# A change to a kernel

A Trainium2 kernel in raw Bass. Each change is traced through the code before it is run; then its result is given, and at the end why.

## The inputs

From the reference program:

~~~python
kernel_name = 'mk_seq_preln_d2_jaxref_r8_9f8cfd'
~~~

The reference program's inputs, by name, type and shape:

~~~text
L0_attn_x: float32 [4, 512, 256]
L0_attn_q_kernel: float32 [16, 256, 128]
L0_attn_kv_kernel: float32 [2, 8, 256, 128]
L0_attn_out_kernel: float32 [16, 128, 256]
L0_attn_q_norm_scale: float32 [128]
L0_attn_k_norm_scale: float32 [128]
L0_ffn_gate_w: float32 [16, 256]
L0_ffn_w1: float32 [16, 352, 256]
L0_ffn_w2: float32 [16, 256, 176]
L0_ffn_shared_w1: float32 [704, 256]
L0_ffn_shared_w2: float32 [256, 352]
L1_attn_Wq: float32 [256, 256]
L1_attn_Wk: float32 [256, 256]
L1_attn_Wv: float32 [256, 256]
L1_attn_Wo: float32 [256, 256]
L1_attn_bo: float32 [256]
L1_ffn_w1: float32 [1024, 256]
L1_ffn_b1: float32 [1024]
L1_ffn_w2: float32 [256, 1024]
L1_ffn_b2: float32 [256]
~~~

## The kernel

This version passes the check below. Parts that the changes do not touch are left out, as marked.

~~~python
from contextlib import ExitStack
import concourse.bass as bass
from concourse import mybir
F32 = mybir.dt.float32
F32R = mybir.dt.float32r
BF16 = mybir.dt.bfloat16
ALU = mybir.AluOpType
ACT = mybir.ActivationFunctionType
AX = mybir.AxisListType
I32 = mybir.dt.int32
P = 128
BATCHES, SEQ, D = 4, 512, 256
TT = SEQ // P
KT = D // P
NTILES = BATCHES * TT
LN_EPS = 1e-5
HEADS0, KV0, HD0 = 16, 8, 128
RMS_EPS = 1e-6
ATTN_SCALE0 = 0.08838834764831845
GROUPS = KV0
STEPS = GROUPS * TT
OLDER_STEPS = STEPS - GROUPS
K_RING, V_RING, PROB_RING, PART_RING = 2 * GROUPS, 4 * GROUPS, 4, 4
LAST_LAG = 10
CHUNKS, STAGES = GROUPS + 4, 3
EXPERTS, INTER, TOP_K, SHARED = 16, 176, 6, 352
FEATS = EXPERTS * INTER + SHARED
FT = -(-FEATS // P)
ROUTE, ROUTED = 17, 16
SHARED_TILES = SHARED // P
WEIGHTED = FT - SHARED_TILES
C_RING = 3
SG_RING = 3
PIECE = 32
HEADS1, HD1 = 16, 16
PAIRS = HEADS1 // 2
HEADS_T = P // HD1
PAIRS_T = HEADS_T // 2
VW = 32
MAX_ROW = 48
STACK_RING = 4
COPIES = ((0, 0, 1), (0, 1, 0))
STACK_ROWS, HEAD_ROWS = 3 * HD1, 64
STACKED = 2 * 16
KEPT_COPIES = 2 * 3 * 16
S1_RING = 3
SCALE1 = 0.25
RAW_USES, FIRST_USES, LAST_USES = 8, 4, 6
DFF = 1024
HT = DFF // P
H_RING = 3
QUANT_EPS = 1e-8
def build(nc, dram, out):
    with ExitStack() as ctx:
        def sem(name):
            return ctx.enter_context(nc.semaphore(name))
        def sb(name, shape, dt=F32, where=None):
            return (where or ctx).enter_context(nc.sbuf_tensor(name, shape, dt))
        ps = ctx.enter_context(nc.psum_tensor("ps", [P, 8, 512], F32))
# ... lines 60 to 62 left out
        xnT = [sb(f"xnT_{part}", [P, KT, SEQ], F32R) for part in ("hi", "lo")]
# ... lines 64 to 72 left out
        part_a = ExitStack()
        wqkv = [sb(f"wqkv_{part}", [P, GROUPS, KT, 4 * P], F32R, part_a) for part in ("hi", "lo")]
        wo = [sb(f"wo0_{part}", [P, HEADS0, D], F32R, part_a) for part in ("hi", "lo")]
        ident_b = sb("ident_b", [P, P], BF16, part_a)
        idle = sb("idle", [P, 1], where=part_a)
        causal = sb("causal", [P, 2, P], BF16, part_a)
        older = sb("older", [P, 2, P], I32, part_a)
        qks = sb("qks", [P, 3, P], where=part_a)
        cos3 = sb("cos3", [P, TT, 3, P], where=part_a)
        sin3 = sb("sin3", [P, TT, 3, P], where=part_a)
        v0 = sb("v0", [P, V_RING, P], where=part_a)
        ssum = sb("ssum", [P, 2, 3], where=part_a)
        msq = sb("msq", [P, 2, 3], where=part_a)
        rms = sb("rms", [P, 2, 3], where=part_a)
        qkT = sb("qkT", [P, K_RING, 3, P], where=part_a)
        nmax = sb("nmax", [P, 2, 2], where=part_a)
        psums = sb("psums", [P, 2, 2], where=part_a)
        rsums = sb("rsums", [P, 2, 2], where=part_a)
        prob = yT[:].rearrange("p a (b h f) -> p (a b) h f", b=2, h=2)
        probT = sb("probT", [P, 2, 2, P], where=part_a)
        parted = sb("parted", [P, PART_RING, 2, 2, P], where=part_a)
        enc = [sb(f"enc_{part}", [P, 2, 2 * P], F32R, part_a) for part in ("hi", "lo")]
        rope1 = sb("rope1", [P, 2, 3 * P], where=part_a)
        rope2 = sb("rope2", [P, 2, 3 * P], where=part_a)
        qkn = sb("qkn", [P, 2, 3 * P], where=part_a)
        cos_in, sin_in = (yT[:, i, :].rearrange("p (t f) -> p t f", t=TT) for i in range(2))
        sq = rope2
# ... lines 100 to 102 left out
        w1moe = [sb(f"w1moe_{part}", [P, FT, KT, 2, P], F32R, part_b) for part in ("hi", "lo")]
        w2moe = [sb(f"w2moe_{part}", [P, FT, D], F32R, part_b) for part in ("hi", "lo")]
        gate = [sb(f"gate_{part}", [P, KT, EXPERTS], F32R, part_b) for part in ("hi", "lo")]
# ... lines 106 to 123 left out
        moe_act = [sb(f"moe_act_{part}", [P, 2, SEQ], F32R, part_b) for part in ("hi", "lo")]
        part_b.close()
        part_c = ExitStack()
        wqk1 = [sb(f"wqk1_{part}", [P, KT, 2 * D], F32R, part_c) for part in ("hi", "lo")]
        wqk1_in = sb("wqk1_in", [P, KT * 2 * D], where=part_c)
        wv1 = [sb(f"wv1_{part}", [P, KT, D], F32R, part_c) for part in ("hi", "lo")]
# ... lines 130 to 138 left out
        xnT1 = [sb(f"xnT1_{part}", [P, KT, SEQ], F32R, part_c) for part in ("hi", "lo")]
# ... lines 140 to 145 left out
        qk1 = [sb(f"qk1_{part}", [P, 2, 2, SEQ], F32R, part_c) for part in ("hi", "lo")]
# ... lines 147 to 160 left out
        hact2 = [sb(f"hact_{part}", [P, H_RING, SEQ], F32R, part_d) for part in ("hi", "lo")]
# ... lines 162 to 181 left out
        out_stored = sem("out_stored")
        half_set = sem("half_set")
        ln_stats, ln_aggr, ln_var = sem("ln_stats"), sem("ln_aggr"), sem("ln_var")
        ln_rstd, xn_ready = sem("ln_rstd"), sem("xn_ready")
        xn_turned, xnT_high, xnT_ready = sem("xn_turned"), sem("xnT_high"), sem("xnT_ready")
        scales_ready, tables0_ready, tables_ready = sem("scales_ready"), sem("tables0_ready"), sem("tables_ready")
        tile_stats, tile_aggr, tile_var = sem("tile_stats"), sem("tile_aggr"), sem("tile_var")
        tile_rstd, tile_normed, tile_turned = sem("tile_rstd"), sem("tile_normed"), sem("tile_turned")
        tile_high, tile_ready = sem("tile_high"), sem("tile_ready")
        projected, squared, v0_kept = sem("projected"), sem("squared"), sem("v0_kept")
        summed, meaned, rms_ready = sem("summed"), sem("meaned"), sem("rms_ready")
        roped, rotated, qk_normed = sem("roped"), sem("rotated"), sem("qk_normed")
        qk_turned, qkT_ready = sem("qk_turned"), sem("qkT_ready")
        scored, merged, max_ready, prob_ready = sem("scored"), sem("merged"), sem("max_ready"), sem("prob_ready")
        inv_ready = sem("inv_ready")
        normed = sem("normed")
        prob_turned, probT_ready, probT_parted = sem("prob_turned"), sem("probT_ready"), sem("probT_parted")
        attended, enc_high, enc_split = sem("attended"), sem("enc_high"), sem("enc_split")
        heads_used, out0_added = sem("heads_used"), sem("out0_added")
        logits_ready, route_step = sem("logits_ready"), sem("route_step")
        comb_turned, comb_step = sem("comb_turned"), sem("comb_step")
        gate_exp = sem("gate_exp")
        gu_ready, silu_ready, gated_ready = sem("gu_ready"), sem("silu_ready"), sem("gated_ready")
        weighted = sem("weighted")
        act_high, act_ready, y_used = sem("act_high"), sem("act_ready"), sem("y_used")
# ... lines 207 to 224 left out
        def wait(eng, s, value):
            if not (isinstance(value, int) and value <= 0):
                eng.wait_ge(s, value)
        def alone(m):
            return m % STEPS < GROUPS
        def with_older(m):
            return m // STEPS * OLDER_STEPS + max(m % STEPS - GROUPS + 1, 0)
# ... lines 232 to 234 left out
        def slot_age(j):
            age = 1
            while sg_slot(j - age) != sg_slot(j):
                age += 1
            return age
        def owners(m):
            owner = [EXPERTS if f < SHARED else min((f - SHARED) // INTER, EXPERTS - 1) for f in range(m * P, m * P + P)]
            starts = [f for f in range(P) if f == 0 or owner[f] != owner[f - 1]]
            return [(owner[f], f, end) for f, end in zip(starts, starts[1:] + [P])]
        c_slot = lambda m: (m - SHARED_TILES) % C_RING
        def c_count(m):
            return 16 * sum(len(owners(i)) for i in range(SHARED_TILES, m + 1) if c_slot(i) == c_slot(m))
        C_COUNTS = [max(c_count(m) for m in range(SHARED_TILES, FT) if c_slot(m) == s) for s in range(C_RING)]
        def c_last(b, m):
            before = [i for i in range(SHARED_TILES, FT) if c_slot(i) == c_slot(m)]
            at = before.index(m)
            return b * WEIGHTED + before[at - 1] - SHARED_TILES + 1 if at else (b - 1) * WEIGHTED + before[-1] - SHARED_TILES + 1
        def s1_slot(p):
            return 1 if p % (2 * TT * PAIRS) == 2 * TT * PAIRS - 1 else p % (2 * TT * PAIRS) % S1_RING
        def s1_age(p):
            age = 1
            while s1_slot(p - age) != s1_slot(p):
                age += 1
            return age
        def raw_before(b):
            if isinstance(b, int) and b in (0, BATCHES):
                return -2 if b == 0 else FIRST_USES + RAW_USES * (BATCHES - 2) + LAST_USES
            return b * RAW_USES - (RAW_USES - FIRST_USES)
        MLP_AFTER = {2: (0,), 3: (1, 2, 3, 4, 5, 6, 7, 8)}
# ... lines 264 to 268 left out
        def _(sp):
            sp.dma_start(ident[:], dram["c_ident"]).then_inc(consts_loaded, 16)
            sp.dma_start(x_res[:, 0, :], dram["x"][0, 0:P]).then_inc(x_loaded[0], 16)
            def load_chunk(j):
                if j >= STAGES + GROUPS:
                    sp.wait_ge(wo_split, j - STAGES - GROUPS + 1)
                elif j >= STAGES:
                    sp.wait_ge(wqkv_split, j - STAGES + 1)
                src = dram["wqkv"][:, j] if j < GROUPS else dram["wo0"][:, 4 * (j - GROUPS):4 * (j - GROUPS) + 4, :]
                sp.dma_start(stage[:, j % STAGES, :], src.rearrange("p c f -> p (c f)")).then_inc(chunk_loaded[j % STAGES], 16)
            load_chunk(0)
            load_chunk(1)
            sp.dma_start(qks[:, 0:2, :], dram["qs"].unsqueeze(0).unsqueeze(0).to_broadcast((P, 2, P))
                         ).then_inc(tables_loaded, 16)
            sp.dma_start(qks[:, 2, :], dram["ks"].unsqueeze(0).to_broadcast((P, P))).then_inc(tables_loaded, 16)
            sp.dma_start(cos_in, dram["c_cos"]).then_inc(tables_loaded, 16)
            sp.dma_start(sin_in, dram["c_sin"]).then_inc(tables_loaded, 16)
            sp.dma_start(older[:], dram["c_older"]).then_inc(older_loaded, 16)
            for j in range(2, STAGES):
                load_chunk(j)
# ... lines 289 to 300 left out
            def keep_comb(b):
                sp.wait_ge(route_step, b * ROUTE + (3 + ROUTE))
                sp.dma_start(comb_rows[b], cT[0:EXPERTS + 1, :]).then_inc(comb_kept, 16)
                sp.wait_ge(comb_kept, 16 * (b + 1))
            def spread_rows(b, m):
                if b >= 1 or m >= SHARED_TILES + C_RING:
                    sp.wait_ge(weighted, c_last(b, m))
                for row, first, end in owners(m):
                    sp.dma_start(c_rows[first:end, c_slot(m), :],
                                 comb_rows[b, row].unsqueeze(0).to_broadcast((end - first, SEQ))
                                 ).then_inc(c_loaded[c_slot(m)], 16)
            def keep_copies(b, tile):
                if b >= 1:
                    for s in range(STACK_RING):
                        sp.wait_ge(stacked[s], STACKED * (2 * (b - 1) + tile + 1))
                for which in range(2):
                    if b == 0:
                        sp.wait_ge(qk1_split, 2 * tile + which + 1)
                    else:
                        sp.wait_ge(raw_used, (raw_before(b) if tile else raw_before(b - 1) + 4) + which + 1)
                    for copy, part in enumerate(COPIES[which]):
                        sp.dma_start(copies[tile, which, :, copy * HD1:(copy + 1) * HD1, :],
                                     qk1[part][:, tile, which, :].bitcast(F32)).then_inc(copies_kept[tile], 16)
            def stack_pair(b, n):
                k = b * PAIRS + n
                if n % PAIRS_T == 0:
                    sp.wait_ge(copies_kept[n // PAIRS_T], KEPT_COPIES * (b + 1))
                if k >= STACK_RING:
                    sp.wait_ge(st_ready, (k - STACK_RING + 1) * 2 * TT)
                for which, dst in enumerate((qst, kst)):
                    h = n % PAIRS_T * 2
                    sp.dma_start(dst[:, n % STACK_RING, :].bitcast(F32),
                                 copies[n // PAIRS_T, which, h:h + 2].rearrange("h r f -> (h r) f")
                                 ).then_inc(stacked[n % STACK_RING], 16)
# ... lines 335 to 380 left out
        def _(pool):
# ... lines 382 to 386 left out
            def rstd(i):
                pool.wait_ge(ln_var, i + 1)
                nc.gpsimd.tensor_tensor(ln_rs[:], ln_ve[:], minus_half[:, 0:TT], ALU.pow).then_inc(ln_rstd, 1)
            def tile_rms(b, t):
                pool.wait_ge(tile_var, b * TT + t + 1)
                nc.gpsimd.tensor_tensor(ln_rs[:, t % TT:t % TT + 1], ln_ve[:, t % TT:t % TT + 1], minus_half[:, 0:1], ALU.pow
                                        ).then_inc(tile_rstd, 1)
            def split_wo(j):
                pool.wait_ge(chunk_high, j + 1)
                c = 4 * (j - GROUPS)
                nc.gpsimd.tensor_tensor(wo[1][:, c:c + 4, :].rearrange("p h f -> p (h f)"), stage[:, j % STAGES, :],
                                        wo[0][:, c:c + 4, :].rearrange("p h f -> p (h f)"), ALU.subtract).then_inc(wo_split, 1)
# ... lines 399 to 424 left out
            def tables(t):
                h2 = HD0 // 2
                three = lambda table, half: table[:, t:t + 1, half].to_broadcast((P, 3, half.stop - half.start))
                nc.gpsimd.tensor_tensor(cos3[:, t], three(cos_in, slice(0, HD0)), qks[:], ALU.mult).then_inc(tables_ready, 1)
                nc.gpsimd.tensor_tensor(sin3[:, t, :, 0:h2], three(sin_in, slice(0, h2)), qks[:, :, h2:HD0], ALU.mult
                                        ).then_inc(tables_ready, 1)
                nc.gpsimd.tensor_tensor(sin3[:, t, :, h2:HD0], three(sin_in, slice(h2, HD0)), qks[:, :, 0:h2], ALU.mult
                                        ).then_inc(tables_ready, 1)
# ... lines 433 to 452 left out
            def add_bias(b):
                xs = x_res[:, b * TT:(b + 1) * TT, :]
                nc.gpsimd.tensor_tensor(xs, xs, bo1[:].unsqueeze(1).to_broadcast((P, TT, D)), ALU.add
                                        ).then_inc(bias_added, 1)
# ... lines 457 to 467 left out
            def norm_apply(i, b):
                pool.wait_ge(xn_turned, i * KT + 1)
                pool.wait_ge(ln_rstd, i + 1)
                for t in range(TT):
                    nc.gpsimd.tensor_scalar(xn[:, t, :], x_res[:, b * TT + t, :], bn_mv[:, t, 0:1], ln_rs[:, t:t + 1],
                                            ALU.subtract, ALU.mult).then_inc(xn_ready, 1)
            def low_part(b, off, parts, high, highs):
                pool.wait_ge(raw_kept, raw_before(b) + off + 1)
                pool.wait_ge(high, highs)
                nc.gpsimd.tensor_tensor(parts[1], raw[:, off % 2, :], parts[0], ALU.subtract).then_inc(raw_used, 1)
            def low_tile(b, off, batch, tile, which):
                low_part(b, off, [x[:, tile, which, :] for x in qk1], qk1_high, batch * 4 + 2 * tile + which + 1)
            def add_out(b, off, half):
                pool.wait_ge(raw_kept, raw_before(b) + off + 1)
                xs = x_res[:, (b - 1) * TT + 2 * half:(b - 1) * TT + 2 * half + 2, :].rearrange("p t d -> p (t d)")
                nc.gpsimd.tensor_tensor(xs, raw[:, off % 2, :], xs, ALU.add).then_inc(raw_used, 1)
# ... lines 484 to 508 left out
        def _(dve):
            V = nc.vector
            def x_tile(b, t):
                return x_res[:, bass.ds(b * TT + t, 1), :].rearrange("p a d -> p (a d)")
            def norm_stats(i, b, tiles=range(TT)):
                for t in tiles:
                    V.bn_stats(bn_st[:, t, :], x_tile(b, t)).then_inc(ln_stats, 1)
                if TT - 1 in tiles:
                    dve.wait_ge(ln_stats, i * TT + TT)
                    V.memset(spare[:, 0:1], 0.0)
                    for t in range(TT):
                        V.bn_aggr(bn_mv[:, t, :], bn_st[:, t, :]).then_inc(ln_aggr, 1)
                    dve.wait_ge(ln_aggr, i * TT + TT)
                    V.tensor_scalar(ln_ve[:], bn_mv[:, :, 1], LN_EPS, None, ALU.add).then_inc(ln_var, 1)
            def norm_apply(i, b, tiles=range(TT)):
                if 0 in tiles:
                    dve.wait_ge(ln_rstd, i + 1)
                    dve.wait_ge(xn_turned, i * KT + 1)
                for t in tiles:
                    V.tensor_scalar(xn[:, t, :], x_tile(b, t), bn_mv[:, t, 0:1], ln_rs[:, t:t + 1],
                                    ALU.subtract, ALU.mult).then_inc(xn_ready, 1)
            def split_xnT(i):
                for c in range(KT):
                    dve.wait_ge(xnT_high, i * KT + c + 1)
                    V.tensor_tensor(xnT[1][:, c, :], ps[:, c, :], xnT[0][:, c, :], ALU.subtract
                                    ).then_inc(xnT_ready, 1)
            V.memset(spare[:, 0:1], 0.0).then_inc(xn_turned, 1)
            def tile_stats_of(b, t):
                i = t % TT
                V.bn_stats(bn_st[:, i, :], x_tile(b, t)).then_inc(tile_stats, 1)
                dve.wait_ge(tile_stats, b * TT + t + 1)
                V.memset(spare[:, 0:1], 0.0)
                V.bn_aggr(bn_mv[:, i, :], bn_st[:, i, :]).then_inc(tile_aggr, 1)
                dve.wait_ge(tile_aggr, b * TT + t + 1)
                V.tensor_scalar(ln_ve[:, i:i + 1], bn_mv[:, i, 1:2], LN_EPS, None, ALU.add).then_inc(tile_var, 1)
            def tile_apply(b, t):
                i = t % TT
                dve.wait_ge(tile_rstd, b * TT + t + 1)
                V.tensor_scalar(xn[:, i, :], x_tile(b, t), bn_mv[:, i, 0:1], ln_rs[:, i:i + 1],
                                ALU.subtract, ALU.mult).then_inc(tile_normed, 1)
            def tile_low(b, t):
                at = slice(t % TT * P, (t % TT + 1) * P)
                dve.wait_ge(tile_high, b * TT + t + 1)
                V.tensor_tensor(xnT[1][:, :, at], ps[:, 2, 0:D].rearrange("p (c f) -> p c f", c=KT), xnT[0][:, :, at],
                                ALU.subtract).then_inc(tile_ready, 1)
            dve.wait_ge(x_loaded[0], 16)
            tile_stats_of(0, 0)
            tile_apply(0, 0)
            tile_low(0, 0)
            def split_wqkv(g):
                dve.wait_ge(chunk_high, g + 1)
                V.tensor_tensor(wqkv[1][:, g].rearrange("p c f -> p (c f)"), stage[:, g % STAGES, :],
                                wqkv[0][:, g].rearrange("p c f -> p (c f)"), ALU.subtract).then_inc(wqkv_split, 1)
            split_wqkv(0)
            dve.wait_ge(tables_loaded, 4 * 16)
            V.tensor_scalar(qks[:, 0:2, :], qks[:, 0:2, :], ATTN_SCALE0 * HD0 ** 0.5, None, ALU.mult
                            ).then_inc(scales_ready, 1)
            V.tensor_scalar(qks[:, 2, :], qks[:, 2, :], HD0 ** 0.5, None, ALU.mult).then_inc(scales_ready, 1)
            dve.wait_ge(scales_ready, 2)
            H2 = HD0 // 2
            def turned_in(table, half):
                return table[:, 0:1, half].to_broadcast((P, 3, H2))
# ... lines 571 to 574 left out
            V.tensor_tensor(sin3[:, 0, :, H2:HD0], turned_in(sin_in, slice(H2, HD0)), qks[:, :, 0:H2], ALU.mult
                            ).then_inc(tables0_ready, 1)
            split_wqkv(1)
            dve.wait_ge(tables0_ready, 3)
            def attention_step(b, n, new, old, following):
                k0, t, g = b * STEPS, n // GROUPS, n % GROUPS
                valid = lambda m: new if m >= 0 else old
                m = n - 6
                if valid(m):
                    k, s = k0 + m, m % 2
                    dve.wait_ge(prob_ready, k + 1)
                    V.reciprocal(rsums[:, s, :], psums[:, s, :]).then_inc(inv_ready, 1)
                m = n - 4
                if valid(m):
                    k, s = k0 + m, m % 2
                    bank = ps[:, 3 + s, :].rearrange("p (h a f) -> p h a f", h=2, a=2)
                    dve.wait_ge(scored, k + 1)
                    if not alone(m):
                        V.memset(spare[:, 1:2], 0.0)
                        V.copy_predicated(bank[:, :, 1, :], older[:], bank[:, :, 0, :]).then_inc(merged, 1)
                m = n - 6
                if valid(m):
                    k, s = k0 + m, m % 2
                    dve.wait_ge(inv_ready, k + 1)
                    V.tensor_tensor(prob[:, m % PROB_RING], prob[:, m % PROB_RING],
                                    rsums[:, s, :].unsqueeze(2).to_broadcast((P, 2, P)), ALU.mult).then_inc(normed, 1)
                m = n - 9
                if valid(m):
                    k, s = k0 + m, m % 2
                    dve.wait_ge(enc_high, k + 1)
                    V.tensor_tensor(enc[1][:, s, :], ps[:, 6, 0:2 * P], enc[0][:, s, :], ALU.subtract
                                    ).then_inc(enc_split, 1)
                m = n - 4
                if valid(m):
                    k, s = k0 + m, m % 2
                    bank = ps[:, 3 + s, :].rearrange("p (h a f) -> p h a f", h=2, a=2)
                    if not alone(m):
                        dve.wait_ge(merged, b * OLDER_STEPS + with_older(m))
                    V.tensor_reduce(nmax[:, s, :], bank[:, :, 1, :], AX.X, ALU.max, negate=True).then_inc(max_ready, 1)
                m = n - 1
                if valid(m):
                    k, s = k0 + m, m % 2
                    dve.wait_ge(rotated, k + 1)
                    dve.wait_ge(rms_ready, k + 1)
                    if old or m >= 2:
                        dve.wait_ge(qk_turned, k - 1)
                    V.tensor_tensor(qkn[:, s, :].rearrange("p (h f) -> p h f", h=3),
                                    rope1[:, s, :].rearrange("p (h f) -> p h f", h=3),
                                    rms[:, s, :].unsqueeze(2).to_broadcast((P, 3, P)), ALU.mult
                                    ).then_inc(qk_normed, 1)
                if new:
# ... lines 626 to 630 left out
                    V.reduce_sum(ssum[:, s, :], sq[:, s, :].rearrange("p (h f) -> p h f", h=3), AX.X
                                 ).then_inc(summed, 1)
                    dve.wait_ge(summed, k + 1)
                    dve.wait_ge(v0_kept, k + 1)
                    if not old and g == 0 and t > 0:
                        dve.wait_ge(tables_ready, 3 * t)
                    V.tensor_tensor(rope1[:, s, :], ps[:, s, 0:3 * P], cos3[:, t, :, :].rearrange("p h f -> p (h f)"), ALU.mult)
                    rh = ps[:, s, 0:3 * P].rearrange("p (h f) -> p h f", h=3)
                    o2 = rope2[:, s, :].rearrange("p (h f) -> p h f", h=3)
                    V.tensor_tensor(o2[:, :, 0:H2], rh[:, :, H2:HD0], sin3[:, t, :, 0:H2], ALU.mult)
                    V.tensor_tensor(o2[:, :, H2:HD0], rh[:, :, 0:H2], sin3[:, t, :, H2:HD0], ALU.mult
                                    ).then_inc(roped, 1)
                if new and (following or t < TT - 1):
                    if g == 1:
                        if not old and t in (0, TT - 1):
                            dve.wait_ge(x_loaded[1 + t // (TT - 1)], 16)
                        tile_stats_of(b, t + 1)
                    if g == 3:
                        tile_apply(b, t + 1)
                    if g == 5:
                        tile_low(b, t + 1)
                m = n - 10
                if valid(m) and m % GROUPS == GROUPS - 1:
                    dve.wait_ge(heads_used, k0 + m + 1)
                    V.tensor_tensor(x_tile(b, m // GROUPS), ps[:, 7, 0:D], x_tile(b, m // GROUPS), ALU.add
                                    ).then_inc(out0_added, 1)
# ... lines 657 to 682 left out
                def link(ins, wait_now=True):
                    links[0] += 1
                    ins.then_inc(route_step, 1)
                    if wait_now:
                        dve.wait_ge(route_step, b * ROUTE + (3 + links[0]))
# ... lines 688 to 711 left out
            def add_half(b, half):
                dve.wait_ge(y_turned, b * 2 + half + 1)
                for t in (2 * half, 2 * half + 1):
                    V.tensor_tensor(x_tile(b, t), ps[:, 7, (t % 2) * D:(t % 2 + 1) * D], x_tile(b, t),
                                    ALU.add).then_inc(y_added, 1)
            def expert_step(b, j, new, old, first=False, last=False):
# ... lines 718 to 724 left out
                def gated():
                    dve.wait_ge(silu_ready, b * FT + j + 1)
                    s = sg_slot(j)
                    V.tensor_tensor(sg[:, s, :], ps[:, 2 + j % 2, :], sg[:, s, :], ALU.mult).then_inc(gated_ready, 1)
                if new and j in (2, 3):
                    gated()
                m = weighted_tile(j)
                if m is not None and (new if m >= 0 else old):
                    k, s = b * FT + m, sg_slot(m)
                    if m < 0 or m >= SHARED_TILES:
                        mt, bt = m % FT, b if m >= 0 else b - 1
                        dve.wait_ge(gated_ready, k + 1)
                        dve.wait_ge(c_loaded[c_slot(mt)], bt * C_COUNTS[c_slot(mt)] + c_count(mt))
                        V.tensor_tensor(sg[:, s, :], c_rows[:, c_slot(mt), :], sg[:, s, :], ALU.mult).then_inc(weighted, 1)
                    if old and j == 2:
                        add_half(b - 1, 0)
# ... lines 741 to 743 left out
                    V.tensor_tensor(moe_act[1][:, m % FT % 2, :], sg[:, s, :], moe_act[0][:, m % FT % 2, :],
                                    ALU.subtract).then_inc(act_ready, 1)
                    if last:
                        first_heads(j - 1)
# ... lines 748 to 757 left out
            def split_moe(j):
                dve.wait_ge(moe_high, j + 1)
                V.tensor_tensor(w1moe[1][:, j], w1_in[:, j % 2], w1moe[0][:, j], ALU.subtract)
                V.tensor_tensor(w2moe[1][:, j, :], w2_in[:, j % 2, :], w2moe[0][:, j, :], ALU.subtract
                                ).then_inc(moe_split, 1)
            def split_weights(count, w, w_in):
                dve.wait_ge(wc_high, count)
                V.tensor_tensor(w[1][:].rearrange("p c f -> p (c f)"), w_in[:], w[0][:].rearrange("p c f -> p (c f)"),
                                ALU.subtract).then_inc(wc_split, 1)
            def split_tile(b, tile, which, bank=0):
                dve.wait_ge(qk1_high, b * 4 + (2 * tile + which + 1))
                V.tensor_tensor(qk1[1][:, tile, which, :], ps[:, bank, :], qk1[0][:, tile, which, :], ALU.subtract
                                ).then_inc(qk1_split, 1)
            def first_heads(j):
                if j in (16, 17):
                    c = j - 16
                    dve.wait_ge(xnT_high, BATCHES * KT + c + 1)
                    V.tensor_tensor(xnT1[1][:, c, :], ps[:, 6, :], xnT1[0][:, c, :], ALU.subtract
                                    ).then_inc(xnT_ready, 1)
                if j in (18, 19, 20, 21):
                    split_tile(0, (j - 18) // 2, (j - 18) % 2, 6)
# ... lines 779 to 833 left out
            def ternary_scales():
                dve.wait_ge(wabs_summed, 1)
                V.tensor_scalar(wscl[:], ps[:, 1, 0:2], 1.0 / (DFF * D), QUANT_EPS, ALU.mult, ALU.max
                                ).then_inc(quant_step, 1)
                dve.wait_ge(quant_step, 4)
                V.tensor_scalar(whalf[:], wscl[:], 0.5, None, ALU.mult).then_inc(quant_step, 1)
                V.tensor_scalar(wmhalf[:], wscl[:], -0.5, None, ALU.mult).then_inc(quant_step, 1)
                dve.wait_ge(quant_step, 6)
            def ternary_weights(i):
                wait(dve, quantized, i)
                V.tensor_scalar(wneg[:], flat[i], wmhalf[:, i:i + 1], None, ALU.is_lt).then_inc(quant_step, 1)
                dve.wait_ge(quant_step, 7 + i)
                V.scalar_tensor_tensor(tern[i], flat[i], whalf[:, i:i + 1], wneg[:], ALU.is_gt, ALU.subtract
                                       ).then_inc(quantized, 1)
# ... lines 848 to 905 left out
        def _(act):
            A = nc.scalar.activation
            def keep_xnT(i):
                for c in range(KT):
                    act.wait_ge(xn_turned, i * KT + c + 2)
                    A(xnT[0][:, c, :], ps[:, c, :], ACT.Copy).then_inc(xnT_high, 1)
            def tile_keep(b, t):
                at = slice(t % TT * P, (t % TT + 1) * P)
                act.wait_ge(tile_turned, b * TT + t + 1)
                A(xnT[0][:, :, at], ps[:, 2, 0:D].rearrange("p (c f) -> p c f", c=KT), ACT.Copy).then_inc(tile_high, 1)
            tile_keep(0, 0)
            def split_chunk(j):
                act.wait_ge(chunk_loaded[j % STAGES], 16 * (j // STAGES + 1))
                dst = wqkv[0][:, j].rearrange("p c f -> p (c f)") if j < GROUPS else (
                    wo[0][:, 4 * (j - GROUPS):4 * (j - GROUPS) + 4, :].rearrange("p h f -> p (h f)"))
                A(dst, stage[:, j % STAGES, :], ACT.Copy).then_inc(chunk_high, 1)
            split_chunk(0)
            split_chunk(1)
            def attention_step(b, n, new, old, following):
# ... lines 925 to 927 left out
                if valid(m):
# ... lines 929 to 932 left out
                    if old or m >= 3:
                        act.wait_ge(probT_parted, b * OLDER_STEPS + with_older(m - 2))
                    A(probT[:, s], ps[:, 5, 0:2 * P].rearrange("p (h f) -> p h f", h=2), ACT.Copy).then_inc(probT_ready, 1)
                m = n - 9
                if valid(m):
                    k, s = k0 + m, m % 2
                    act.wait_ge(attended, k + 1)
                    if old or m >= 2:
                        act.wait_ge(heads_used, k - 1)
                    A(enc[0][:, s, :], ps[:, 6, 0:2 * P], ACT.Copy).then_inc(enc_high, 1)
                if new:
                    k, s = k0 + n, n % 2
                    act.wait_ge(projected, k + 1)
                    if old or n >= 2:
                        act.wait_ge(rotated, k - 1)
                    A(sq[:, s, :], ps[:, s, 0:3 * P], ACT.Square).then_inc(squared, 1)
                    if old:
                        act.wait_ge(attended, k - V_RING + GROUPS + 1)
                    A(v0[:, n % V_RING, :], ps[:, s, 3 * P:4 * P], ACT.Copy).then_inc(v0_kept, 1)
                m = n - 2
                if valid(m):
                    k = k0 + m
                    act.wait_ge(qk_turned, k + 1)
                    A(qkT[:, m % K_RING, :, :], ps[:, 2, 0:3 * P].rearrange("p (h f) -> p h f", h=3), ACT.Copy
                      ).then_inc(qkT_ready, 1)
                if new and (following or t < TT - 1) and g == 5:
                    tile_keep(b, t + 1)
                m = n - 4
                if valid(m):
                    k, s = k0 + m, m % 2
                    act.wait_ge(max_ready, k + 1)
                    if not old and m == 0:
                        act.wait_ge(tables_ready, 3 * (TT - 1))
                    if old or m >= 2:
                        act.wait_ge(inv_ready, k - 1)
                    if old or m >= PROB_RING:
                        act.wait_ge(prob_turned, k - PROB_RING + 1)
                    for h in range(2):
                        ins = A(prob[:, m % PROB_RING, h, :], ps[:, 3 + s, (2 * h + 1) * P:(2 * h + 2) * P], ACT.Exp,
                                bias=nmax[:, s, h:h + 1], accum_out=psums[:, s, h:h + 1])
                    ins.then_inc(prob_ready, 1)
            for n in range(STEPS):
                if n + 2 < CHUNKS:
                    split_chunk(n + 2)
                attention_step(0, n, True, False, True)
            with act.Fori(1, BATCHES - 1) as b:
                for n in range(STEPS):
                    attention_step(b, n, True, True, True)
            for n in range(STEPS):
                attention_step(BATCHES - 1, n, True, True, False)
            for n in range(LAST_LAG):
# ... lines 984 to 986 left out
            def split_moe(j):
                act.wait_ge(moe_loaded[j % 2], 32 * (j // 2 + 1))
                A(w1moe[0][:, j], w1_in[:, j % 2], ACT.Copy)
                A(w2moe[0][:, j, :], w2_in[:, j % 2, :], ACT.Copy).then_inc(moe_high, 1)
            def expert_step(b, j, new, old, first=False, last=False):
                if first and j + 2 < FT:
# ... lines 993 to 996 left out
                if m is not None and (new if m >= 0 else old):
# ... lines 998 to 1003 left out
                    if old or m >= 2:
                        act.wait_ge(y_used, k - age + 1)
                    A(moe_act[0][:, m % FT % 2, :], sg[:, sg_slot(m), :], ACT.Copy).then_inc(act_high, 1)
                if last:
                    first_heads(j - 1)
                if new and j == FT and not last:
                    keep_xnT(b + 1)
                if new and j == 0:
                    act.wait_ge(route_step, b * ROUTE + 3 + 2)
                    A(gexp, lg[:], ACT.Exp).then_inc(gate_exp, 1)
                if new and j < FT and j not in (2, 3):
                    silu(b, j, old)
                if old and j == 1:
                    act.wait_ge(y_used, b * FT)
                    for c in range(KT):
                        A(yT[:, c, :], ps[:, 4 + c, :], ACT.Copy).then_inc(yT_ready, 1)
            def silu(b, j, old):
                k, age = b * FT + j, slot_age(j)
                act.wait_ge(gu_ready, k + 1)
                if old or j >= age:
                    act.wait_ge(act_ready, k - age + 1)
                A(sg[:, sg_slot(j), :], ps[:, j % 2, :], ACT.Silu).then_inc(silu_ready, 1)
            def split_weights(loaded, w, w_in):
                act.wait_ge(loaded, 16)
                A(w[0][:].rearrange("p c f -> p (c f)"), w_in[:], ACT.Copy).then_inc(wc_high, 1)
            def split_tile(b, tile, which, bank=0, old=True):
                if old and which == 0:
                    act.wait_ge(copies_kept[tile], KEPT_COPIES * b)
                act.wait_ge(qk1_ready, b * 4 + (2 * tile + which + 1))
                A(qk1[0][:, tile, which, :], ps[:, bank, :], ACT.Copy).then_inc(qk1_high, 1)
            def keep_values(b, half, old, bank=0):
                if old and half == 0:
                    act.wait_ge(o1_ready, b * (PAIRS // 2))
                act.wait_ge(v_ready, 2 * b + half + 1)
                A(v1[:, 2 * half:2 * half + 2, :].rearrange("p t (h c) -> p t h c", h=HEADS1)[:, :, :, 0:HD1],
                  ps[:, bank, :].rearrange("p (t h c) -> p t h c", t=2, h=HEADS1), ACT.Copy).then_inc(v_kept, 1)
            def first_heads(j):
                if j in (16, 17):
                    c = j - 16
                    act.wait_ge(xn_turned, BATCHES * KT + c + 2)
                    A(xnT1[0][:, c, :], ps[:, 6, :], ACT.Copy).then_inc(xnT_high, 1)
                if j in (18, 19, 20, 21):
                    split_tile(0, (j - 18) // 2, (j - 18) % 2, 6, False)
                if j in (22, 23):
                    act.wait_ge(c_consts_ready, 2)
                    keep_values(0, j - 22, False, 6)
            act.wait_ge(gate_loaded, 16)
            A(gate[0][:], gate_in, ACT.Copy).then_inc(gate_high, 1)
            split_moe(0)
            split_moe(1)
# ... lines 1054 to 1066 left out
            def keep_raw(b, off):
                wait(act, raw_used, raw_before(b) + off - 1)
                A(raw[:, off % 2, :], ps[:, 0, :], ACT.Copy).then_inc(raw_kept, 1)
            def pair_step(b, n, new, old, following):
                kb, kq = b * PAIRS, b * (PAIRS // 2)
                valid = lambda m: new if m >= 0 else old
                for i in range(2 * TT):
# ... lines 1074 to 1087 left out
                    if old and (n, i) in (((3, 2), (3, 4)) if new else ((3, 0), (3, 2))):
                        c = i // 2 - 1 if new else i // 2
                        act.wait_ge(on_turned, KT * b - 1 + c)
                        A(oTn[:, c, :], ps[:, 0, :], ACT.Copy).then_inc(oTn_ready, 1)
                    if new and (n, i) in ((3, 6), (4, 0)):
                        j, c = b + BATCHES + 1, n - 3
# ... lines 1094 to 1103 left out
                    if n % 2 == 0 and i == 4 and valid((n - 4) // 2):
                        u = (n - 4) // 2
                        act.wait_ge(o1_ready, kq + u + 1)
                        if old or u >= 2:
                            act.wait_ge(o1_turned, kq + u - 1)
                        A(oT1[:, u % 2, :], ps[:, 6, :], ACT.Copy).then_inc(oT1_kept, 1)
            act.wait_ge(c_rest_loaded, 2 * 16)
            for n in range(PAIRS):
# ... lines 1112 to 1118 left out
            def mlp_step(b, f, new, old, following):
                if new and f < HT:
# ... lines 1121 to 1126 left out
                    if old or f >= age:
                        act.wait_ge(h_used, k - age + 1)
                    A(hact2[0][:, s, :], hact[:, s, :], ACT.Copy).then_inc(h_high, 1)
                if following and f == HT:
                    keep_xnT(b + 2 * BATCHES + 1)
# ... lines 1132 to 1146 left out
        def _(pe):
            MM, T = nc.tensor.matmul, nc.tensor.transpose
            def split_product(out, left, right, first, last):
                MM(out, left[0], right[1], start=first, stop=False)
                MM(out, left[1], right[0], start=False, stop=False)
                return MM(out, left[0], right[0], start=False, stop=last)
            def turn_xn(i):
                pe.wait_ge(xn_ready, i * TT + TT)
                for c in range(KT):
                    for t in range(TT):
                        ins = T(ps[:, c, t * P:(t + 1) * P], xn[:, t, c * P:(c + 1) * P], ident[:])
                    ins.then_inc(xn_turned, 1)
            pe.wait_ge(consts_loaded, 16)
            pe.wait_ge(masks_loaded, 32)
            def turn_tile(b, t):
                i = t % TT
                pe.wait_ge(tile_normed, b * TT + t + 1)
                for c in range(KT):
                    ins = T(ps[:, 2, c * P:(c + 1) * P], xn[:, i, c * P:(c + 1) * P], ident[:])
                ins.then_inc(tile_turned, 1)
            turn_tile(0, 0)
            def attention_step(b, n, new, old, following):
# ... lines 1169 to 1202 left out
                if valid(m):
                    k = k0 + m
                    pe.wait_ge(qk_normed, k + 1)
                    if old or m >= 1:
                        pe.wait_ge(qkT_ready, k)
                    if new and (following or n // GROUPS < TT - 1) and n % GROUPS == 6:
                        pe.wait_ge(tile_ready, b * TT + n // GROUPS + 2)
                    for h in range(3):
                        ins = T(ps[:, 2, h * P:(h + 1) * P], qkn[:, m % 2, h * P:(h + 1) * P], ident[:])
                    ins.then_inc(qk_turned, 1)
                m = n - 3
                if valid(m):
                    k, s = k0 + m, m % 2
                    pe.wait_ge(qkT_ready, k + 1)
                    if old or m >= 2:
                        pe.wait_ge(prob_ready, k - 1)
                    bank = ps[:, 3 + s, :].rearrange("p (h a f) -> p h a f", h=2, a=2)
                    if alone(m):
                        MM(bank[:, :, 1, :], ident_b[:], causal[:], start=True, stop=False, skip_group_check=True)
                    for h in range(2):
                        for part in ((1,) if alone(m) else (0, 1)):
                            ins = MM(bank[:, h, part, :], qkT[:, m % K_RING, h, :],
                                     qkT[:, (m if part else m - GROUPS) % K_RING, 2, :],
                                     start=not alone(m) and h == 0 and part == 0,
                                     stop=h == 1 and part == 1, skip_group_check=True)
                    ins.then_inc(scored, 1)
                if new and (following or n // GROUPS < TT - 1) and n % GROUPS == 5:
                    pe.wait_ge(qkT_ready, k0 + n - 1)
                    turn_tile(b, n // GROUPS + 1)
                m = n - 10
                if valid(m):
                    k, s, g = k0 + m, m % 2, m % GROUPS
                    pe.wait_ge(enc_split, k + 1)
                    if not old and m < GROUPS and g % 2 == 0:
                        pe.wait_ge(wo_split, g // 2 + 1)
                    if g == 0 and (old or m >= GROUPS):
                        pe.wait_ge(out0_added, b * TT + m // GROUPS)
# ... lines 1240 to 1244 left out
                if valid(m):
                    k = k0 + m
                    pe.wait_ge(normed, k + 1)
                    if old or m >= 1:
                        pe.wait_ge(probT_ready, k)
# ... lines 1250 to 1266 left out
            def turn_half(b, half):
                for t in (2 * half, 2 * half + 1):
                    for c in range(KT):
                        ins = T(ps[:, 7, (t % 2) * D + c * P:(t % 2) * D + (c + 1) * P],
                                yT[:, c, t * P:(t + 1) * P], ident[:])
                ins.then_inc(y_turned, 1)
            def expert_step(b, j, new, old, first=False, last=False):
                k = b * FT + j
                def down(m):
                    pe.wait_ge(act_ready, b * FT + m + 1)
                    if old and m == 0:
                        pe.wait_ge(yT_ready, b * KT)
                    for c in range(KT):
                        ins = split_product(ps[:, 4 + c, :], [w[:, m % FT, c * P:(c + 1) * P] for w in w2moe],
                                            [a[:, m % FT % 2, :] for a in moe_act], m % FT == 0, m % FT == FT - 1)
                    ins.then_inc(y_used, 1)
# ... lines 1283 to 1326 left out
            with pe.Fori(1, BATCHES - 1) as b:
                for j in range(FT + 1):
                    expert_step(b, j, True, True)
            def project_tile(b, tile, which, bank=0, xnT=xnT):
                at = which * D + tile * P
                for c in range(KT):
                    ins = split_product(ps[:, bank, :], [w[:, c, at:at + P] for w in wqk1],
                                        [x[:, c, :] for x in xnT], c == 0, c == KT - 1)
                ins.then_inc(qk1_ready, 1)
            def project_values(b, half, bank=0, xnT=xnT):
                for t in (2 * half, 2 * half + 1):
                    for c in range(KT):
                        ins = split_product(ps[:, bank, t % 2 * D:(t % 2 + 1) * D], [x[:, c, t * P:(t + 1) * P] for x in xnT],
                                            [w[:, c, :] for w in wv1], c == 0, c == KT - 1)
                ins.then_inc(v_ready, 1)
            def turn_chunk(i, c):
                if c == 0:
                    pe.wait_ge(xn_ready, i * TT + TT)
                for t in range(TT):
                    ins = T(ps[:, 0, t * P:(t + 1) * P], xn[:, t, c * P:(c + 1) * P], ident[:])
                ins.then_inc(xn_turned, 1)
            def turn_out(b, c):
                for t in range(TT):
                    ins = T(ps[:, 0, t * P:(t + 1) * P], otok[:, t, c * P:(c + 1) * P], ident[:])
                ins.then_inc(on_turned, 1)
            def project_out(b, half):
                for t in (2 * half, 2 * half + 1):
                    for c in range(KT):
                        ins = MM(ps[:, 0, (t % 2) * D:(t % 2 + 1) * D],
                                 oTn[:, c, t * P:(t + 1) * P], wo1[:, c, :], start=c == 0, stop=c == KT - 1)
                ins.then_inc(out1_ready, 1)
# ... lines 1358 to 1506 left out
                def down(m):
                    pe.wait_ge(h_split, b * HT + m + 1)
                    if old and m == 0:
                        pe.wait_ge(yT_ready, (b + BATCHES) * KT)
                    for c in range(KT):
                        for part in (1, 0):
                            ins = MM(ps[:, 4 + c, :], wt2[:, m % HT, c * P:(c + 1) * P],
                                     hact2[part][:, m % HT % H_RING, :], start=m % HT == 0 and part == 1,
                                     stop=m % HT == HT - 1 and part == 0)
                    ins.then_inc(h_used, 1)
# ... lines 1517 to 1563 left out
def kernel(**inputs):
# ... lines 1565 to 1567 left out
    def tiles(a, k):
        return np.ascontiguousarray(a.reshape(k, P, -1).transpose(1, 0, 2))
# ... lines 1570 to 1613 left out
    for name, a in arrays.items():
        a = np.ascontiguousarray(a)
        feeds[f"in_{name}"] = a
        dram[name] = nc.dram_tensor(f"in_{name}", a.shape, mybir.dt.from_np(a.dtype), kind="ExternalInput").ap()
    dram["copies"] = nc.dram_tensor("copies", (2, 2, HEADS_T, HEAD_ROWS, SEQ), F32, kind="Internal").ap()
    dram["comb_rows"] = nc.dram_tensor("comb_rows", (BATCHES, EXPERTS + 1, SEQ), F32, kind="Internal").ap()
    out = nc.dram_tensor("out_x", (BATCHES, SEQ, D), F32, kind="ExternalOutput").ap()
# ... lines 1621 to 1624 left out
~~~

## The check

Each version is built for the chip and then run in the instruction-level simulator with its race detector on. The run must end, and the outputs must be finite and agree with the reference within bounds. A version can fail by a data race, a semaphore race, a deadlock, NaN or inf, wrong values, a read of memory that it has not written, or a refusal by the build. The simulator fills memory that was never written with NaN and refuses most reads of bytes that still belong to an earlier tile.

## Change 1, to the kernel above

~~~diff
--- before.py
+++ after.py
@@ -84,7 +84,8 @@
         ssum = sb("ssum", [P, 2, 3], where=part_a)
         msq = sb("msq", [P, 2, 3], where=part_a)
         rms = sb("rms", [P, 2, 3], where=part_a)
-        qkT = sb("qkT", [P, K_RING, 3, P], where=part_a)
+        kT = [sb(f"kT_{part}", [P, K_RING, P], F32R, part_a) for part in ("hi", "lo")]
+        qT = [sb(f"qT_{part}", [P, 2, 2 * P], F32R, part_a) for part in ("hi", "lo")]
         nmax = sb("nmax", [P, 2, 2], where=part_a)
         psums = sb("psums", [P, 2, 2], where=part_a)
         rsums = sb("rsums", [P, 2, 2], where=part_a)
@@ -191,7 +192,7 @@
         projected, squared, v0_kept = sem("projected"), sem("squared"), sem("v0_kept")
         summed, meaned, rms_ready = sem("summed"), sem("meaned"), sem("rms_ready")
         roped, rotated, qk_normed = sem("roped"), sem("rotated"), sem("qk_normed")
-        qk_turned, qkT_ready = sem("qk_turned"), sem("qkT_ready")
+        qk_turned, qkT_high, qkT_ready = sem("qk_turned"), sem("qkT_high"), sem("qkT_ready")
         scored, merged, max_ready, prob_ready = sem("scored"), sem("merged"), sem("max_ready"), sem("prob_ready")
         inv_ready = sem("inv_ready")
         normed = sem("normed")
@@ -591,13 +592,8 @@
                     dve.wait_ge(scored, k + 1)
                     if not alone(m):
                         V.memset(spare[:, 1:2], 0.0)
-                        V.copy_predicated(bank[:, :, 1, :], older[:], bank[:, :, 0, :]).then_inc(merged, 1)
-                m = n - 6
-                if valid(m):
-                    k, s = k0 + m, m % 2
-                    dve.wait_ge(inv_ready, k + 1)
-                    V.tensor_tensor(prob[:, m % PROB_RING], prob[:, m % PROB_RING],
-                                    rsums[:, s, :].unsqueeze(2).to_broadcast((P, 2, P)), ALU.mult).then_inc(normed, 1)
+                        new_at = m // GROUPS % 2
+                        V.copy_predicated(bank[:, :, new_at, :], older[:], bank[:, :, 1 - new_at, :]).then_inc(merged, 1)
                 m = n - 9
                 if valid(m):
                     k, s = k0 + m, m % 2
@@ -610,7 +606,7 @@
                     bank = ps[:, 3 + s, :].rearrange("p (h a f) -> p h a f", h=2, a=2)
                     if not alone(m):
                         dve.wait_ge(merged, b * OLDER_STEPS + with_older(m))
-                    V.tensor_reduce(nmax[:, s, :], bank[:, :, 1, :], AX.X, ALU.max, negate=True).then_inc(max_ready, 1)
+                    V.tensor_reduce(nmax[:, s, :], bank[:, :, m // GROUPS % 2, :], AX.X, ALU.max, negate=True).then_inc(max_ready, 1)
                 m = n - 1
                 if valid(m):
                     k, s = k0 + m, m % 2
@@ -640,6 +636,13 @@
                     V.tensor_tensor(o2[:, :, 0:H2], rh[:, :, H2:HD0], sin3[:, t, :, 0:H2], ALU.mult)
                     V.tensor_tensor(o2[:, :, H2:HD0], rh[:, :, 0:H2], sin3[:, t, :, H2:HD0], ALU.mult
                                     ).then_inc(roped, 1)
+                m = n - 2
+                if valid(m):
+                    k = k0 + m
+                    dve.wait_ge(qkT_high, k + 1)
+                    V.tensor_tensor(qT[1][:, m % 2, :], ps[:, 2, 0:2 * P], qT[0][:, m % 2, :], ALU.subtract)
+                    V.tensor_tensor(kT[1][:, m % K_RING, :], ps[:, 2, 2 * P:3 * P], kT[0][:, m % K_RING, :], ALU.subtract
+                                    ).then_inc(qkT_ready, 1)
                 if new and (following or t < TT - 1):
                     if g == 1:
                         if not old and t in (0, TT - 1):
@@ -953,10 +956,19 @@
                 if valid(m):
                     k = k0 + m
                     act.wait_ge(qk_turned, k + 1)
-                    A(qkT[:, m % K_RING, :, :], ps[:, 2, 0:3 * P].rearrange("p (h f) -> p h f", h=3), ACT.Copy
-                      ).then_inc(qkT_ready, 1)
+                    if old or m >= 2:
+                        act.wait_ge(scored, k - 1)
+                    A(qT[0][:, m % 2, :], ps[:, 2, 0:2 * P], ACT.Copy)
+                    A(kT[0][:, m % K_RING, :], ps[:, 2, 2 * P:3 * P], ACT.Copy).then_inc(qkT_high, 1)
                 if new and (following or t < TT - 1) and g == 5:
                     tile_keep(b, t + 1)
+                m = n - 6
+                if valid(m):
+                    k, s, r = k0 + m, m % 2, m % PROB_RING
+                    act.wait_ge(inv_ready, k + 1)
+                    for h in range(2):
+                        ins = A(prob[:, r, h, :], prob[:, r, h, :], ACT.Copy, scale=rsums[:, s, h:h + 1])
+                    ins.then_inc(normed, 1)
                 m = n - 4
                 if valid(m):
                     k, s = k0 + m, m % 2
@@ -967,8 +979,9 @@
                         act.wait_ge(inv_ready, k - 1)
                     if old or m >= PROB_RING:
                         act.wait_ge(prob_turned, k - PROB_RING + 1)
+                    at = m // GROUPS % 2
                     for h in range(2):
-                        ins = A(prob[:, m % PROB_RING, h, :], ps[:, 3 + s, (2 * h + 1) * P:(2 * h + 2) * P], ACT.Exp,
+                        ins = A(prob[:, m % PROB_RING, h, :], ps[:, 3 + s, (2 * h + at) * P:(2 * h + at + 1) * P], ACT.Exp,
                                 bias=nmax[:, s, h:h + 1], accum_out=psums[:, s, h:h + 1])
                     ins.then_inc(prob_ready, 1)
             for n in range(STEPS):
@@ -1218,13 +1231,14 @@
                         pe.wait_ge(prob_ready, k - 1)
                     bank = ps[:, 3 + s, :].rearrange("p (h a f) -> p h a f", h=2, a=2)
                     if alone(m):
-                        MM(bank[:, :, 1, :], ident_b[:], causal[:], start=True, stop=False, skip_group_check=True)
+                        MM(bank[:, :, 0, :], ident_b[:], causal[:], start=True, stop=False, skip_group_check=True)
                     for h in range(2):
-                        for part in ((1,) if alone(m) else (0, 1)):
-                            ins = MM(bank[:, h, part, :], qkT[:, m % K_RING, h, :],
-                                     qkT[:, (m if part else m - GROUPS) % K_RING, 2, :],
-                                     start=not alone(m) and h == 0 and part == 0,
-                                     stop=h == 1 and part == 1, skip_group_check=True)
+                        out = bank[:, h, 0, :] if alone(m) else bank[:, h]
+                        keys = [x[:, m % GROUPS, :] if alone(m) else x[:, m % GROUPS::GROUPS, :] for x in kT]
+                        for q, key in ((0, 1), (1, 0), (0, 0)):
+                            ins = MM(out, qT[q][:, m % 2, h * P:(h + 1) * P], keys[key],
+                                     start=not alone(m) and h == 0 and (q, key) == (0, 1),
+                                     stop=h == 1 and (q, key) == (0, 0), skip_group_check=True)
                     ins.then_inc(scored, 1)
                 if new and (following or n // GROUPS < TT - 1) and n % GROUPS == 5:
                     pe.wait_ge(qkT_ready, k0 + n - 1)
~~~

### Trace

1. The hunks in order.
 - SBUF: `qkT` (16*3*128*4 = 24576 B) becomes `kT` hi/lo (16384 B) and `qT` hi/lo (4096 B), all F32R.
 - Semaphores: `qkT_high` is added.
 - Vector: the `prob` scaling is removed from DVE. `copy_predicated` and `tensor_reduce` take the half `m // GROUPS % 2` of banks 3 and 4. A new n-2 block writes `qT[1]`, `kT[1]` from bank 2 and now increments `qkT_ready`.
 - Scalar: the n-2 block writes `qT[0]`, `kT[0]`, waits `scored`, increments `qkT_high`. A new n-6 block scales `prob` and increments `normed`. Exp reads half `at`.
 - Tensor: the causal product goes to half 0. Scores are three F32R products over both key slots at once.

2. Do halves and key slots agree? `keys` takes `x[:, m % GROUPS::GROUPS, :]`, slots g and g+8, into `bank[:, h]`, shape [128, 2, 128], 256 columns. Block m writes slot m % 16.
 - m=3: tile 0, alone, slot 3, out half 0, `at` = 0.
 - m=11: tile 1, slots 3 (old) and 11 (new), `new_at` = 1.
 - m=19: tile 2, slot 3 is now new, slot 11 old, `new_at` = 0.
 - m=31: tile 3, `new_at` = 1. In the next pass m=-1 gives -1//8 % 2 = 1, slot 15, the same.
 STEPS is 32, so tile parity repeats in each batch. DVE and ACT use the same expression.

3. Does the start flag lose a partial sum? Not alone: `start` holds only for h=0, (0,1). It clears the bits of the whole bank and writes the 256 columns of h=0. The first product of h=1 finds clear bits and overwrites, then two products add. The Trainium skill's PSUM page allows this: first_mm only on the first matmul issued there, later groups on disjoint columns. Alone: the causal product starts and covers half 0 of both heads, and all six products add. Half 1 stays unused, since the reduce and Exp take `at` = 0 and the merge is skipped. The sums are right.

4. Can a key slot be overwritten while still read? Slot m % 16 was last read by the scores of m-8, as the old key, or earlier where m-8 is alone. ACT waits `scored, k - 1` before writing, so m-2 is scored. For m=16 that is m=14 scored, and m=8 was the last reader of slot 0. At a batch change m=0 replaces slot 0, last read by m=24 of the previous batch, which is m-8 again. `qT` has two slots, and m-2 is exactly the previous user. DVE's low writes come after `qkT_high`, which ACT increments after that wait, so they inherit it. Each read slot was written first: tile 0 reads one slot, and tile 1 is the first to read both.

5. Bank 2. PE turns m, ACT reads twice, its second copy increments `qkT_high`, and DVE waits `k + 1` and reads. Its second subtraction increments `qkT_ready`. PE's next turn waits `qkT_ready, k`, hence m-1 subtracted. `turn_tile` at n % 8 = 5 waits `qkT_ready, k0 + n - 1`, covering m = n-2. ACT then runs `tile_keep`, DVE `tile_low`, and PE waits `tile_ready` at n % 8 = 6 before turning again. On ACT and DVE the first of each pair has no increment, but the skill states that these two queues are strict FIFO, and the later increment comes from a later instruction on the same engine. ACT and DVE never meet in this bank.

6. The moved scaling. ACT waits `inv_ready, k + 1`; DVE increments that after `prob_ready, k + 1`, so both Exp results and `rsums` have landed. Does removing the DVE block free `rsums` too early? The reciprocal of m+2 overwrites slot s after `prob_ready` of m+2. ACT issues that Exp in step m+6, after its n-6 block of m in that same step, so the scaling is complete first. `psums` is still guarded by `inv_ready, k - 1` before Exp. `nmax` for m is rewritten only after DVE has waited `prob_ready` of m-2 in the same step. PE still waits `normed, k + 1`, and the second head's copy carries that increment. The ring slot is reused only after `prob_turned, k - PROB_RING + 1`.

7. Is there a wait cycle? In step 20 ACT waits qk_turned for m=18 (PE step 20), scored for m=16 (PE step 19) and inv_ready for m=14. Exp of m=16 already waited inv_ready of m=14, so that level is not new. DVE reaches its n-2 block after raising `max_ready` of m=16 and doing the rope of n=20; it needs `qkT_high` of m=18. ACT reaches that after `v0_kept` of n=20, with nothing from DVE's later part of the step. PE's turn of m=18 needs qk_normed from DVE step 19. At g=5 the chain turn, keep, subtract, `turn_tile`, `tile_keep`, `tile_low` is in the same order on all three engines. In the drain `valid(n-2)` holds for n=0 and 1 on each engine, and the counts match.
 ACT's probT block and PE's prob turn have their m in left-out lines. If ACT's probT block took m = n-6, it would stand before its own scaling; its m is not printed and is not guessed at.

8. Operand legality. ACT writing F32R from PSUM and DVE subtracting with one PSUM input follow the rule of at most one PSUM tensor input. Both matmul operands are F32R, the moving operand's partition step is one row, and 256 columns lie in one bank. A [P,1] scale pointer on an ACTIVATE is stated by the skill. The bf16 causal product and the F32R products meet only in fp32 PSUM. Start offsets are multiples of 4 bytes.

9. Names and precision. `qkT` has no remaining use in the printed code; `out` in the PE step is a local name and hides nothing used there. The three products drop only lo*lo, as `split_product` does.

10. Layout. Later part_a buffers move down 4096 B, so part_b overlays them differently. Printed ACT and DVE `split_moe` writes follow their own last attention steps, whose waits on `attended` and `heads_used` cover the readers. The waits of the part_b loads are left out and stay unproven.

11. Forecast: no fault follows from the printed lines. The riskiest new access is ACT's read of `rsums` in the n-6 block against DVE's next reciprocal, closed by `dve.wait_ge(prob_ready, k + 1)` with ACT's order. The remaining doubt lies in the unprinted stage offsets and the moved overlay. The expectation is a pass.

Verdict before the run: it passes the check (chance of passing: 80 in 100).

### Result

The version passed the check. It also gave the right result on a Trainium2 chip.

## Why change 1 passed

A near version deadlocked:

~~~text
DeadlockException: Deadlock detected!
simulate(): machine quiescent with 16 timeline(s) still parked — deadlock:
  Core 0: PE waits for DVE, DVE waits for ACT, ACT waits for PE.
  The program has branches, so an instruction said to be still to come may never run.
  Core 0: PE is stuck at I-10901 (EventSemaphore, just before kernel.py:1178): qkT_ready (Sem162) is 3 and must be >= 4. DVE I-2036 (TensorTensor, kernel.py:593) would add 1, but comes 3 instructions after I-2031, where DVE is stuck; 92 more instructions would add to it.
  Core 0: DVE is stuc
~~~

From that version to this one:

~~~diff
--- before.py
+++ after.py
@@ -586,11 +586,4 @@
                     dve.wait_ge(prob_ready, k + 1)
                     V.reciprocal(rsums[:, s, :], psums[:, s, :]).then_inc(inv_ready, 1)
-                m = n - 3
-                if valid(m):
-                    k = k0 + m
-                    dve.wait_ge(qkT_high, k + 1)
-                    V.tensor_tensor(qT[1][:, m % 2, :], ps[:, 2, 0:2 * P], qT[0][:, m % 2, :], ALU.subtract)
-                    V.tensor_tensor(kT[1][:, m % K_RING, :], ps[:, 2, 2 * P:3 * P], kT[0][:, m % K_RING, :], ALU.subtract
-                                    ).then_inc(qkT_ready, 1)
                 m = n - 4
                 if valid(m):
@@ -644,4 +637,11 @@
                     V.tensor_tensor(o2[:, :, H2:HD0], rh[:, :, 0:H2], sin3[:, t, :, H2:HD0], ALU.mult
                                     ).then_inc(roped, 1)
+                m = n - 2
+                if valid(m):
+                    k = k0 + m
+                    dve.wait_ge(qkT_high, k + 1)
+                    V.tensor_tensor(qT[1][:, m % 2, :], ps[:, 2, 0:2 * P], qT[0][:, m % 2, :], ALU.subtract)
+                    V.tensor_tensor(kT[1][:, m % K_RING, :], ps[:, 2, 2 * P:3 * P], kT[0][:, m % K_RING, :], ALU.subtract
+                                    ).then_inc(qkT_ready, 1)
                 if new and (following or t < TT - 1):
                     if g == 1:
~~~

The easiest place to break is bank 2 at `g == 5`. Before `turn_tile`, PE runs `pe.wait_ge(qkT_ready, k0 + n - 1)`. At n=5 in the first batch that is 4, so the subtraction for m=3 must be complete. In this version DVE reaches it in its own step 5: `m = n - 2`, `dve.wait_ge(qkT_high, k + 1)`, both subtractions, then `tile_low(b, t + 1)`. ACT likewise copies m=3 before `tile_keep`, so the fourth increment needs nothing from the turned tile.

The near version subtracts under `m = n - 3`, so m=3 falls in DVE step 6, after `tile_low` of step 5. That `tile_low` waits `tile_high`, ACT's `tile_keep` waits `tile_turned`, and PE's `turn_tile` stands behind the wait for 4. The message shows this ring: "PE waits for DVE, DVE waits for ACT, ACT waits for PE", `qkT_ready` at 3 and needing 4, and DVE I-2036, which would add 1, lying behind the stuck I-2031. I-2031 is likely the `tile_high` wait; the message is cut before naming it.

The rule comes from the code and message: an increment needed to start a chain must not stand behind that chain's last wait on an in-order queue.

The trace in hindsight. The forecast was right. Steps 5 and 7 decided it: step 5 recounts `k0 + n - 1` as covering m = n-2, and step 7 puts subtract, `turn_tile`, `tile_keep` and `tile_low` in one order, which is exactly the order that the near version breaks. Step 7's "(PE step 20)" for the turn rests on a left-out offset, and its probT remark leaves another open. Step 10 left the part_b loads unproven. The pass settles these doubts for the checker: no deadlock from the probT offset, no reported overlay race. The correct result on the chip is one run and proves no ordering by itself.

To carry over. When a change makes a completion semaphore come from a later engine in a software pipeline, compare the largest count any consumer waits for in a step with the producer's step offset, and check that this increment stands before any wait on what the consumer issues next.
